# Pre-normalised graph message passing with per-source sums added to node features

A Trainium2 kernel in raw Bass, and a series of changes to it. Each change is traced through the code, then its result is given.

The 12,500 edges form 98 tiles of 128. GpSimd gathers both endpoint rows of each tile, the vector engine computes means and scales, the scalar engine centres and rectifies, and the tensor engine transposes the rows and multiplies them by the weights, with activations and weights each split into a high and a low part. The vector engine builds each message in `zb`, and a matmul with an equality matrix sums messages of equal source over a group of two or three tiles into `agg_ps`. The sums pass through a ring of 52 SBUF slots, and GpSimd adds them by indirect DMA to `out`, into which the sync engine has copied `x`. Every order between engines, and many on one engine, comes from explicit semaphore counts.

## The reference

~~~python
import numpy as np
import jax
import jax.numpy as jnp
def _softmax(x, axis=-1):
    return jax.nn.softmax(x, axis=axis)
def _gelu(x):
    return jax.nn.gelu(x, approximate=True)
def _silu(x):
    return jax.nn.silu(x)
def _sigmoid(x):
    return jax.nn.sigmoid(x)
def _layernorm(x, axis=-1, eps=1e-05):
    m = jnp.mean(x, axis=axis, keepdims=True)
    v = jnp.var(x, axis=axis, keepdims=True)
    return (x - m) / jnp.sqrt(v + eps)
def _scatter_add(tgt, idx, src, axis=0):
    return tgt.at[idx].add(src)
def _segment_sum(src, seg, n):
    return jax.ops.segment_sum(src, seg, n)
kernel_name = 'mk_gnn_preln_d1_gnn_r64_dbebd1'
def setup_inputs(seed: int=0):
    np.random.seed(seed)
    _w = jnp.asarray
    def _rec_inputs():
        import jax
        import jax.numpy as jnp
        _gk = jax.random.key(seed)
        x = -8.776e-05 + 1 * jax.random.normal(jax.random.fold_in(_gk, 1), (50000, 512), jnp.float32)
        src = jax.random.randint(jax.random.fold_in(_gk, 2), (12500,), 0, 50000, jnp.int32)
        dst = jnp.minimum((50000 * jax.random.uniform(jax.random.fold_in(_gk, 3), (12500,)) ** 2.0).astype(jnp.int32), 49999)
        _o = jnp.argsort(dst, stable=True)
        src = src[_o]
        dst = dst[_o]
        return (x, src, dst)
    x, src, dst = _rec_inputs()
    def _L0_gnn_setup():
        import jax, jax.numpy as jnp
        import numpy as np
        N_NODES = 10000
        N_EDGES = 2500
        D_FEAT = 512
        OUT_CH = 512
        key = jax.random.key(seed)
        k1, k2, k3, k4 = jax.random.split(key, 4)
        x = jax.random.normal(k1, (N_NODES, D_FEAT), dtype=jnp.float32)
        edge_index = jax.random.randint(k2, (N_EDGES, 2), 0, N_NODES, dtype=jnp.int64)
        W = jax.random.normal(k3, (OUT_CH, 2 * D_FEAT), dtype=jnp.float32) / np.sqrt(2 * D_FEAT)
        b = jax.random.normal(k4, (OUT_CH,), dtype=jnp.float32) * 0.01
        return {'x': x, 'edge_index': edge_index, 'num_local_nodes': N_NODES, 'W': W, 'b': b}
    _L0_gnn_all = _L0_gnn_setup()
    _L0_gnn_in = {k: v for k, v in _L0_gnn_all.items() if k in ('W', 'b')}
    del _L0_gnn_all
    return {'x': x, 'src': src, 'dst': dst, 'L0_gnn_W': _L0_gnn_in['W'], 'L0_gnn_b': _L0_gnn_in['b']}
def reference(x, src, dst, L0_gnn_W, L0_gnn_b):
    import jax
    import jax.numpy as jnp
    def _L0_gnn_ref(x, edge_index, num_local_nodes, W, b):
        import jax, jax.numpy as jnp
        import numpy as np
        N_NODES = 10000
        N_EDGES = 2500
        D_FEAT = 512
        OUT_CH = 512
        src = edge_index[:, 0]
        tgt = edge_index[:, 1]
        x_i = x[src]
        x_j = x[tgt]
        x_ij = jnp.concatenate([x_i, x_j], axis=1)
        m_ij = jax.nn.relu(x_ij @ W.T + b)
        out = jax.ops.segment_sum(m_ij, src, num_segments=num_local_nodes)
        return out
    edge_index_t = jnp.stack([src, dst], axis=1)
    h = jnp.maximum(_layernorm(x, axis=-1), 0.0)
    x = x + _L0_gnn_ref(h, edge_index_t, 50000, L0_gnn_W, L0_gnn_b)
    return x
_drawn_inputs = setup_inputs
def setup_inputs(seed=0):
    import zlib
    import numpy as np
    out = dict(_drawn_inputs(seed))
    spreads = {}
    factors = {'L0_gnn_b': 8.0}
    for name, (base, spread) in spreads.items():
        noise = np.random.default_rng([zlib.crc32(name.encode()), seed]).standard_normal(out[name].shape)
        drawn = base * np.exp(spread * noise) if base else spread * noise
        out[name] = jnp.asarray(drawn.astype(out[name].dtype))
    for name, factor in factors.items():
        out[name] = (out[name] * factor).astype(out[name].dtype)
    return out
~~~

## The kernel

This version passes the check below.

~~~python
import concourse.bass as bass
from concourse import mybir
from contextlib import ExitStack
def gnn_message_passing_kernel(
    nc: bass.Bass,
    x: bass.AP,
    node_cols: bass.AP,
    src_rows: bass.AP,
    w_chunks: bass.AP,
    bias: bass.AP,
    out: bass.AP,
):
    F32 = mybir.dt.float32
    F32R = mybir.dt.float32r
    I32 = mybir.dt.int32
    ALU = mybir.AluOpType
    ACT = mybir.ActivationFunctionType
    P = 128
    N, D = x.shape
    TILES = node_cols.shape[1] // 2
    OUT = bias.shape[1]
    SIDES = 2
    KD = D // P
    K = SIDES * KD
    EPS = 1e-5
    TRIPLES = 12
    FIRST3 = TILES - 2 - 3 * TRIPLES
    GROUPS = ([(f, 2) for f in range(0, FIRST3, 2)] + [(f, 3) for f in range(FIRST3, TILES - 2, 3)]
              + [(TILES - 2, 2)])
    W_LOADS = 4
    W_POOL = 5
    XS = 8
    RAMP = 4
    RING = 52
    FIRST_ADD = 56
    ROWS = 4
    LANES = 32
    COPY_RUNS = 16
    COPY_ROWS = COPY_RUNS * 25
    COPIES = N // COPY_ROWS
    COPY_SLOTS = 5
    COPY_AHEAD = 3
    SMALL_ROUNDS = 2
    SMALL_PIECE = 5 * D * 4
    assert N % COPY_ROWS == 0 and COPIES % COPY_SLOTS == 0 and TILES % 8 == 2 and RING % 8 == 4 and OUT == D and D == 512
    assert FIRST_ADD <= RING + 4 <= TILES - 12 and FIRST3 >= RING + 4 and FIRST3 % 2 == 0 and TRIPLES % 2 == 0
    ctx = ExitStack()
    with ctx:
        def sb(name, shape, dt):
            return ctx.enter_context(nc.sbuf_tensor(name, shape, dt))
        def ps(name, shape):
            return ctx.enter_context(nc.psum_tensor(name, shape, F32))
        def sem(name):
            return ctx.enter_context(nc.semaphore(name))
        w_hi = sb("w_hi", [P, K, OUT], F32R)
        w_lo = sb("w_lo", [P, K, OUT], F32R)
        bias_bc = sb("bias_bc", [P, OUT], F32)
        node_i = sb("node_i", [P, 2 * TILES], I32)
        src_f = sb("src_f", [P, TILES], F32)
        spare_i = sb("spare_i", [P, 3], I32)
        spare_f = sb("spare_f", [P, 3], F32)
        to_spare = sb("to_spare", [P, TILES], F32)
        identity = sb("identity", [P, P], F32)
        earlier = sb("earlier", [P, 3 * P], F32)
        eps = sb("eps", [P, 1], F32)
        warm = sb("warm", [P, 1], F32)
        add_i = sb("add_i", [P, TILES], I32)
        xg = sb("xg", [P, XS, SIDES, D], F32)
        stats = sb("stats", [P, 2, SIDES, 6], F32)
        mean_var = sb("mean_var", [P, 2, SIDES, 2], F32)
        std = sb("std", [P, 2, SIDES], F32)
        rough = sb("rough", [P, 2, SIDES], F32)
        newton = sb("newton", [P, 3, 2, SIDES], F32)
        rstd = sb("rstd", [P, 2, 2, SIDES], F32)
        neg_mean = sb("neg_mean", [P, 2, SIDES], F32)
        ht_hi = sb("ht_hi", [P, 2, SIDES, KD * P], F32R)
        ht_lo = sb("ht_lo", [P, 2, SIDES, KD * P], F32R)
        row_lanes = sb("row_lanes", [P, ROWS, 2 * P], I32)
        src_row = sb("src_row", [P, 3 * P], I32)
        same = sb("same", [P, 6, P], F32R)
        found = sb("found", [P, 3 * P], F32)
        count = sb("count", [P, 2], F32)
        move = sb("move", [P, 2], F32)
        zb = sb("zb", [P, OUT], F32)
        m_hi = sb("m_hi", [P, 3, OUT], F32R)
        m_lo = sb("m_lo", [P, 3, OUT], F32R)
        ring = sb("ring", [P, RING, OUT], F32)
        ht_ps = [[ps(f"ht_ps{b}{s}", [P, KD * P]) for s in range(SIDES)] for b in range(2)]
        z_ps = [ps(f"z_ps{s}", [P, OUT]) for s in range(SIDES)]
        agg_ps = [ps(f"agg_ps{b}", [P, OUT]) for b in range(2)]
        nodes_loaded = sem("nodes_loaded")
        w_loaded = [sem(f"w_loaded{n}") for n in range(W_LOADS)]
        bias_loaded = sem("bias_loaded")
        copied = [sem(f"copied{j}") for j in range(COPY_SLOTS)]
        consts = sem("consts")
        eps_made = sem("eps_made")
        spare_made = sem("spare_made")
        x_arrived = [sem(f"x_arrived{b}") for b in range(XS)]
        first_arrived = [sem(f"first_arrived{s}") for s in range(SIDES)]
        first_mean = sem("first_mean")
        lanes_made = sem("lanes_made")
        row_arrived = [sem(f"row_arrived{b}") for b in range(ROWS)]
        row_spread = sem("row_spread")
        scattered = sem("scattered")
        src_cast = sem("src_cast")
        w_hi_ready = sem("w_hi_ready")
        w_lo_ready = sem("w_lo_ready")
        w_rest_ready = sem("w_rest_ready")
        stats_done = sem("stats_done")
        var_ready = sem("var_ready")
        std_ready = sem("std_ready")
        rstd_done = sem("rstd_done")
        mean_ready = sem("mean_ready")
        h_ready = sem("h_ready")
        transposed = sem("transposed")
        hi_ready = sem("hi_ready")
        lo_ready = sem("lo_ready")
        half_done = sem("half_done")
        mm_done = sem("mm_done")
        half_scaled = sem("half_scaled")
        biased = sem("biased")
        mhi_ready = sem("mhi_ready")
        mlo_ready = sem("mlo_ready")
        same_ready = sem("same_ready")
        counted = sem("counted")
        moved = sem("moved")
        add_ready = sem("add_ready")
        agg_done = sem("agg_done")
        ring_filled = sem("ring_filled")
        last_filled = sem("last_filled")
        def place(t, b):
            if not isinstance(t, int) or t < FIRST3:
                return b, t - b, 2
            if t >= TILES - 2:
                return 1 - b, t - b, 2
            pos = (t - FIRST3) % 3
            return pos, t - pos, 3
        def sums_before(t, b):
            pos, first, size = place(t, b)
            if isinstance(t, int) and first == 0:
                return 0
            last = place(first - 1, 1)[2] if isinstance(t, int) else 2
            return first - last + min(pos + 1, last)
        block = ctx.enter_context(nc.Block(no_gpsimd_drain=True))
        @block.sync
        def _(sp):
            sp.dma_start(node_i[:, :], node_cols).then_inc(nodes_loaded, 16)
            w_of = w_chunks.rearrange("p (k o) -> p k o", o=OUT)
            for n in range(W_LOADS):
                if n == 2:
                    for side in range(SIDES):
                        sp.wait_ge(first_arrived[side], 16)
                ks = slice(n * K // W_LOADS, (n + 1) * K // W_LOADS)
                sp.dma_start(ring[:, ks, :], w_of[:, ks, :]).then_inc(w_loaded[n], 16)
            sp.dma_start(bias_bc[:, :], bias.to_broadcast([P, OUT])).then_inc(bias_loaded, 16)
            out_runs = out[0:N, :].rearrange("(c a b) d -> c a (b d)", a=COPY_RUNS, c=COPIES)
            x_runs = x.rearrange("(c a b) d -> c a (b d)", a=COPY_RUNS, c=COPIES)
            rounds = COPIES // COPY_SLOTS
            def copy(n, j, piece=None):
                if j >= COPY_AHEAD:
                    sp.wait_ge(copied[j - COPY_AHEAD], 16 * (n + 1))
                elif not (isinstance(n, int) and n == 0):
                    sp.wait_ge(copied[j - COPY_AHEAD + COPY_SLOTS], 16 * n)
                sp.dma_start(out_runs[COPY_SLOTS * n + j], x_runs[COPY_SLOTS * n + j], max_dma_last_dim=piece
                             ).then_inc(copied[j], 16)
            for n in range(SMALL_ROUNDS):
                for j in range(COPY_SLOTS):
                    copy(n, j, SMALL_PIECE)
            with sp.Fori(SMALL_ROUNDS, rounds - 1) as n:
                for j in range(COPY_SLOTS):
                    copy(n, j)
            for j in range(COPY_SLOTS):
                copy(rounds - 1, j, SMALL_PIECE)
            sp.wait_ge(scattered, 16 * TILES)
        @block.gpsimd
        def _(pool):
            def gather_side(t, s):
                b = t % XS
                if s == 0 and t >= RAMP:
                    pool.wait_ge(transposed, SIDES * (max(t - XS, (t - RAMP + 1) // 2) + 1))
                if t == 0 and s == 0:
                    pool.wait_ge(nodes_loaded, 16)
                column = s * TILES + t
                nc.gpsimd.indirect_dma_start(
                    out=xg[:, b, s, :], out_offset=None, in_=x,
                    in_offset=bass.IndirectOffsetOnAxis(ap=node_i[:, column:column + 1], axis=0),
                    bounds_check=last_node, oob_is_err=False
                ).then_inc(first_arrived[s] if t == 0 else x_arrived[b], 16)
            def add(group):
                first, size = GROUPS[group]
                if group == 0:
                    for j in range(COPY_SLOTS):
                        pool.wait_ge(copied[j], 16 * (COPIES // COPY_SLOTS))
                else:
                    pool.wait_ge(scattered, 16 * first)
                if group < len(GROUPS) - 1:
                    pool.wait_ge(add_ready, first + size)
                for t in range(first, first + size):
                    if group == len(GROUPS) - 1:
                        pool.wait_ge(add_ready, t + 1)
                    if t == TILES - 1:
                        pool.wait_ge(last_filled, 1)
                    else:
                        pool.wait_ge(ring_filled, t + 1)
                    nc.gpsimd.indirect_dma_start(
                        out=out, out_offset=bass.IndirectOffsetOnAxis(ap=add_i[:, t:t + 1], axis=0),
                        in_=ring[:, t % RING, :], in_offset=None, bounds_check=last_row,
                        compute_op=ALU.add).then_inc(scattered, 16)
            nc.gpsimd.memset(row_lanes[:, :, :], 0).then_inc(lanes_made, 1)
            last_node = pool.to_reg(N - 1)
            last_row = pool.to_reg(N + 3 * P - 1)
            nc.gpsimd.iota(spare_i[:, :], pattern=[[P, 3]], base=N, channel_multiplier=1).then_inc(spare_made, 1)
            nc.gpsimd.memset(eps[:, :], EPS).then_inc(eps_made, 1)
            pool.wait_ge(consts, 2)
            nc.gpsimd.affine_select(out=identity[:, :], in_=identity[:, :], compare_op=ALU.not_equal, fill=1.0,
                                    base=0, pattern=[[-1, P]], channel_multiplier=1).then_inc(consts, 1)
            nc.gpsimd.affine_select(out=earlier[:, 2 * P:], in_=earlier[:, 2 * P:], compare_op=ALU.is_gt,
                                    fill=0.0, base=0, pattern=[[-1, P]], channel_multiplier=1
                                    ).then_inc(consts, 1)
            for t in range(FIRST_ADD):
                if t == RAMP:
                    for k in range(W_POOL, K):
                        pool.wait_ge(w_hi_ready, k + 1)
                        nc.gpsimd.tensor_tensor(w_lo[:, k, :], ring[:, k, :], w_hi[:, k, :].bitcast(F32),
                                                ALU.subtract).then_inc(w_rest_ready, 1)
                for s in range(SIDES):
                    gather_side(t, s)
            gathered = SIDES * FIRST_ADD
            for group, (first, size) in enumerate(GROUPS):
                add(group)
                if size == 3:
                    wanted = gathered + 3
                else:
                    wanted = SIDES * FIRST_ADD + 2 + group * 17 // 8
                while gathered < min(wanted, SIDES * TILES):
                    gather_side(gathered // SIDES, gathered % SIDES)
                    gathered += 1
        @block.vector
        def _(dve):
            def statistics(t, m):
                b = m % 2
                dve.wait_ge(x_arrived[m], 4 * (t - m) + (0 if m == 0 else 32))
                for s in range(SIDES):
                    nc.vector.bn_stats(stats[:, b, s, :], xg[:, m, s, :]).then_inc(stats_done, 1)
            def aggregate(t, b):
                if isinstance(t, int):
                    dve.wait_ge(stats_done, SIDES * (t + 1))
                for s in range(SIDES):
                    nc.vector.bn_aggr(mean_var[:, b, s, :], stats[:, b, s, :]).then_inc(var_ready, 1)
                dve.wait_ge(var_ready, SIDES * (t + 1))
                nc.vector.tensor_scalar(neg_mean[:, b, :], mean_var[:, b, :, 0], -1.0, None, ALU.mult
                                        ).then_inc(mean_ready, 1)
            def scales(t, q):
                first = t - 1
                dve.wait_ge(std_ready, t + 1)
                nc.vector.reciprocal(rough[:, :, :], std[:, :, :]).then_inc(rstd_done, 2)
                dve.wait_ge(rstd_done, 5 * first + 2)
                nc.vector.scalar_tensor_tensor(out=newton[:, 0, :, :], in0=mean_var[:, :, :, 1], scalar=EPS,
                                               in1=rough[:, :, :], op0=ALU.add, op1=ALU.mult
                                               ).then_inc(rstd_done, 2)
                dve.wait_ge(rstd_done, 5 * first + 4)
                nc.vector.tensor_tensor(newton[:, 1, :, :], newton[:, 0, :, :], rough[:, :, :], ALU.mult
                                        ).then_inc(rstd_done, 2)
                dve.wait_ge(rstd_done, 5 * first + 6)
                nc.vector.tensor_scalar(newton[:, 2, :, :], newton[:, 1, :, :], -0.5, 1.5, ALU.mult, ALU.add
                                        ).then_inc(rstd_done, 2)
                dve.wait_ge(rstd_done, 5 * first + 8)
                nc.vector.tensor_tensor(rstd[:, q, :, :], newton[:, 2, :, :], rough[:, :, :], ALU.mult
                                        ).then_inc(rstd_done, 2)
            def low_parts(t, b):
                for s in range(SIDES):
                    dve.wait_ge(hi_ready, SIDES * t + s + 1)
                    nc.vector.tensor_tensor(ht_lo[:, b, s, :], ht_ps[b][s][:, :], ht_hi[:, b, s, :].bitcast(F32),
                                            ALU.subtract).then_inc(lo_ready, 1)
            def first_half(t, m):
                q, b = m // 2 % 2, m % 2
                dve.wait_ge(rstd_done, 5 * (t - b + 2))
                if not (isinstance(t, int) and t == 0):
                    dve.wait_ge(mlo_ready, t)
                dve.wait_ge(half_done, t + 1)
                nc.vector.scalar_tensor_tensor(out=zb[:, :], in0=z_ps[0][:, :], scalar=rstd[:, q, b, 0:1],
                                               in1=bias_bc[:, :], op0=ALU.mult, op1=ALU.add).then_inc(half_scaled, 1)
            def second_half(t, m):
                q, b = m // 2 % 2, m % 2
                dve.wait_ge(half_scaled, t + 1)
                dve.wait_ge(mm_done, t + 1)
                if not isinstance(t, int):
                    dve.wait_ge(stats_done, SIDES * (t + 4))
                nc.vector.scalar_tensor_tensor(out=zb[:, :], in0=z_ps[1][:, :], scalar=rstd[:, q, b, 1:2],
                                               in1=zb[:, :], op0=ALU.mult, op1=ALU.add).then_inc(biased, 1)
            def same_source(t, m):
                b = m % 2
                pos, first, size = place(t, b)
                if size == 3:
                    if b == 0 or pos == 0:
                        dve.wait_ge(row_arrived[m // 2], 2 * (t - m) + 16)
                    nc.vector.stream_shuffle(src_row[:, pos * P:(pos + 1) * P], row_lanes[:, m // 2, b * P:(b + 1) * P],
                                             [0] * LANES).then_inc(row_spread, 1)
                    dve.wait_ge(row_spread, t + 1)
                elif isinstance(t, int) and t == TILES - 2:
                    dve.wait_ge(row_arrived[m // 2], 2 * (t - m) + 16)
                    for half in range(2):
                        nc.vector.stream_shuffle(src_row[:, half * P:(half + 1) * P],
                                                 row_lanes[:, m // 2, (1 - half) * P:(2 - half) * P], [0] * LANES
                                                 ).then_inc(row_spread, 1)
                    dve.wait_ge(row_spread, t + 2)
                elif b == 0:
                    dve.wait_ge(row_arrived[m // 2], 2 * (t - m) + 16)
                    nc.vector.stream_shuffle(src_row[:, 0:2 * P], row_lanes[:, m // 2, :], [0] * LANES
                                             ).then_inc(row_spread, 2)
                    dve.wait_ge(row_spread, t + 2)
                if not (isinstance(t, int) and t < 2):
                    dve.wait_ge(agg_done, sums_before(t, b))
                width = (pos + 1) * P
                block = pos * (pos + 1) // 2
                row = src_row[:, 0:width]
                mine = src_f[:, bass.ds(t, 1)]
                nc.vector.tensor_scalar(same[:, block:block + pos + 1, :].rearrange("p a j -> p (a j)"), row, mine,
                                        None, ALU.is_equal).then_inc(same_ready, 1)
                nc.vector.scalar_tensor_tensor(out=found[:, 0:width], in0=row, scalar=mine,
                                               in1=earlier[:, 3 * P - width:], op0=ALU.is_equal, op1=ALU.mult,
                                               accum_out=count[:, b:b + 1]).then_inc(counted, 1)
            def lanes(t, b):
                dve.wait_ge(counted, t + 1)
                nc.vector.scalar_tensor_tensor(out=move[:, b:b + 1], in0=count[:, b:b + 1], scalar=0.5,
                                               in1=to_spare[:, bass.ds(t, 1)], op0=ALU.is_gt, op1=ALU.mult
                                               ).then_inc(moved, 1)
                dve.wait_ge(moved, t + 1)
                nc.vector.tensor_tensor(add_i[:, bass.ds(t, 1)], move[:, b:b + 1], src_f[:, bass.ds(t, 1)],
                                        ALU.add).then_inc(add_ready, 1)
            def message_low(t, b):
                pos = place(t, b)[0]
                dve.wait_ge(mhi_ready, t + 1)
                nc.vector.scalar_tensor_tensor(out=m_lo[:, pos, :], in0=zb[:, :], scalar=0.0,
                                               in1=m_hi[:, pos, :].bitcast(F32), op0=ALU.max, op1=ALU.subtract
                                               ).then_inc(mlo_ready, 1)
            def step(s, m):
                b = m % 2
                def has(d):
                    return not isinstance(s, int) or 0 <= s + d < TILES
                if has(2):
                    statistics(s + 2, (m + 2) % XS)
                if has(-1):
                    second_half(s - 1, (m - 1) % XS)
                if has(2):
                    aggregate(s + 2, b)
                if has(-1):
                    same_source(s - 1, (m - 1) % XS)
                if has(1):
                    low_parts(s + 1, 1 - b)
                if has(-1):
                    message_low(s - 1, 1 - b)
                    lanes(s - 1, 1 - b)
                if has(0):
                    first_half(s, m)
                if b == 1 and has(2):
                    scales(s + 2, (m + 1) % XS // 2 % 2)
            nc.vector.memset(identity[:, :], 0.0).then_inc(consts, 1)
            nc.vector.memset(earlier[:, :], 1.0).then_inc(consts, 1)
            dve.wait_ge(nodes_loaded, 16)
            dve.wait_ge(spare_made, 1)
            nc.vector.tensor_copy(src_f[:, :], node_i[:, 0:TILES]).then_inc(src_cast, 1)
            nc.vector.tensor_copy(spare_f[:, :], spare_i[:, :]).then_inc(src_cast, 1)
            dve.wait_ge(src_cast, 2)
            for b in range(2):
                nc.vector.scalar_tensor_tensor(out=to_spare[:, b:FIRST3:2], in0=src_f[:, b:FIRST3:2], scalar=-1.0,
                                               in1=spare_f[:, b:b + 1].to_broadcast([P, FIRST3 // 2]),
                                               op0=ALU.mult, op1=ALU.add).then_inc(src_cast, 1)
            for b in range(3):
                nc.vector.scalar_tensor_tensor(out=to_spare[:, FIRST3 + b:TILES - 2:3],
                                               in0=src_f[:, FIRST3 + b:TILES - 2:3], scalar=-1.0,
                                               in1=spare_f[:, b:b + 1].to_broadcast([P, TRIPLES]),
                                               op0=ALU.mult, op1=ALU.add).then_inc(src_cast, 1)
            nc.vector.scalar_tensor_tensor(out=to_spare[:, TILES - 2:], in0=src_f[:, TILES - 2:], scalar=-1.0,
                                           in1=spare_f[:, 0:2], op0=ALU.mult, op1=ALU.add).then_inc(src_cast, 1)
            def w_low_parts(first, end):
                for k in range(first, end):
                    dve.wait_ge(w_hi_ready, k + 1)
                    nc.vector.tensor_tensor(w_lo[:, k, :], ring[:, k, :], w_hi[:, k, :].bitcast(F32),
                                            ALU.subtract).then_inc(w_lo_ready, 1)
            def first_moments(s, mean_sem):
                dve.wait_ge(first_arrived[s], 16)
                nc.vector.bn_stats(stats[:, 0, s, :], xg[:, 0, s, :]).then_inc(stats_done, 1)
                dve.wait_ge(stats_done, s + 1)
                nc.vector.bn_aggr(mean_var[:, 0, s, :], stats[:, 0, s, :]).then_inc(var_ready, 1)
                dve.wait_ge(var_ready, s + 1)
                nc.vector.tensor_scalar(neg_mean[:, 0, s:s + 1], mean_var[:, 0, s, 0:1], -1.0, None, ALU.mult
                                        ).then_inc(mean_sem, 1)
            def first_low_part(s):
                dve.wait_ge(hi_ready, s + 1)
                nc.vector.tensor_tensor(ht_lo[:, 0, s, :], ht_ps[0][s][:, :], ht_hi[:, 0, s, :].bitcast(F32),
                                        ALU.subtract).then_inc(lo_ready, 1)
            first_moments(0, first_mean)
            first_moments(1, mean_ready)
            w_low_parts(0, 2)
            first_low_part(0)
            w_low_parts(2, 3)
            first_low_part(1)
            w_low_parts(3, KD)
            statistics(1, 1)
            aggregate(1, 1)
            w_low_parts(KD, W_POOL)
            scales(1, 0)
            dve.wait_ge(bias_loaded, 16)
            dve.wait_ge(consts, 4)
            dve.wait_ge(src_cast, 8)
            for s in range(0, 3):
                step(s, s)
            rounds = (FIRST3 - 2) // XS
            with dve.Fori(3, 3 + XS * (rounds - 1) + 1, XS) as s:
                for d in range(XS):
                    step(s + d, (3 + d) % XS)
            for s in range(3 + XS * rounds, TILES + 1):
                step(s, s % XS)
            dve.wait_ge(agg_done, TILES)
            nc.vector.tensor_copy(ring[:, (TILES - 1) % RING, :], agg_ps[0][:, :]).then_inc(last_filled, 1)
        @block.scalar
        def _(act):
            def load_row(t, slot):
                act.dma_start(row_lanes[0::LANES, slot, :],
                              src_rows[0:1, bass.ds(t * P, 2 * P)].to_broadcast([P // LANES, 2 * P])
                              ).then_inc(row_arrived[slot], 16)
            def w_high_parts(first, end):
                for k in range(first, end):
                    if k % (K // W_LOADS) == 0:
                        act.wait_ge(w_loaded[k // (K // W_LOADS)], 16)
                    nc.scalar.copy(w_hi[:, k, :], ring[:, k, :]).then_inc(w_hi_ready, 1)
            def high_parts(t, b):
                for s in range(SIDES):
                    act.wait_ge(transposed, SIDES * t + s + 1)
                    if s == 0 and not (isinstance(t, int) and t < 2):
                        act.wait_ge(mm_done, t - 1)
                    nc.scalar.copy(ht_hi[:, b, s, :], ht_ps[b][s][:, :]).then_inc(hi_ready, 1)
            def centre(t, m):
                b = m % 2
                act.wait_ge(mean_ready, t + 1)
                for s in range(SIDES):
                    nc.scalar.activation(xg[:, m, s, :], xg[:, m, s, :], ACT.Relu, bias=neg_mean[:, b, s:s + 1]
                                         ).then_inc(h_ready, 1)
            def deviations(t):
                act.wait_ge(var_ready, SIDES * (t + 1))
                nc.scalar.activation(std[:, :, :], mean_var[:, :, :, 1], ACT.Sqrt, bias=eps[:, :]
                                     ).then_inc(std_ready, 2)
            def message_high(t, b):
                act.wait_ge(biased, t + 1)
                if not (isinstance(t, int) and t < 2):
                    act.wait_ge(agg_done, sums_before(t, b))
                nc.scalar.activation(m_hi[:, place(t, b)[0], :], zb[:, :], ACT.Relu).then_inc(mhi_ready, 1)
            def store_sum(t, bank, again):
                act.wait_ge(agg_done, t + 1)
                slot = t - RING if again else t
                nc.scalar.copy(ring[:, bass.ds(slot, 1), :].rearrange("p a o -> p (a o)"), agg_ps[bank][:, :]
                               ).then_inc(ring_filled, 1)
            def store_pair(t, again):
                if again:
                    act.wait_ge(scattered, 16 * (t - RING) + 32)
                for b in range(2):
                    store_sum(t + b, b, again)
            def step(s, m, again=False):
                b = m % 2
                def has(d):
                    return not isinstance(s, int) or 0 <= s + d < TILES
                triple = isinstance(s, int) and FIRST3 <= s - 4 < TILES - 2 and (s - 4 - FIRST3) % 3 == 0
                if triple:
                    act.wait_ge(scattered, 16 * (s - 1 - RING))
                    store_sum(s - 4, 0, True)
                    store_sum(s - 3, 1, True)
                    if s == TILES - 1:
                        store_sum(s - 2, 0, True)
                if has(1):
                    high_parts(s + 1, 1 - b)
                if has(-1):
                    message_high(s - 1, 1 - b)
                if has(2):
                    if b == 1:
                        deviations(s + 2)
                    centre(s + 2, (m + 2) % XS)
                if triple and s < TILES - 1:
                    store_sum(s - 2, 0, True)
                if b and has(-3) and place(s - 3, 0)[2] == 2:
                    store_pair(s - 3, again)
                if b and has(-3) and has(2 * ROWS - 2):
                    act.wait_ge(counted, s - 1)
                    load_row(s + 2 * ROWS - 3, (m - 3) % XS // 2)
            act.wait_ge(lanes_made, 1)
            for pair in range(ROWS):
                load_row(2 * pair, pair)
            act.wait_ge(eps_made, 1)
            nc.scalar.activation(warm[:, :], eps[:, :], ACT.Sqrt)
            w_high_parts(0, KD)
            def first_centre(s, mean_sem):
                act.wait_ge(mean_sem, 1)
                nc.scalar.activation(xg[:, 0, s, :], xg[:, 0, s, :], ACT.Relu, bias=neg_mean[:, 0, s:s + 1]
                                     ).then_inc(h_ready, 1)
            def first_high_part(s):
                act.wait_ge(transposed, s + 1)
                nc.scalar.copy(ht_hi[:, 0, s, :], ht_ps[0][s][:, :]).then_inc(hi_ready, 1)
            first_centre(0, first_mean)
            first_centre(1, mean_ready)
            first_high_part(0)
            first_high_part(1)
            w_high_parts(KD, K)
            deviations(1)
            centre(1, 1)
            for s in range(0, 3):
                step(s, s)
            with act.Fori(3, RING - XS, XS) as s:
                for d in range(XS):
                    step(s + d, (3 + d) % XS)
            for s in range(RING - 1, RING + 3):
                step(s, s % XS)
            rounds = (FIRST3 - RING - 2) // XS
            if rounds:
                with act.Fori(RING + 3, RING + 3 + XS * (rounds - 1) + 1, XS) as s:
                    for d in range(XS):
                        step(s + d, (RING + 3 + d) % XS, again=True)
            for s in range(RING + 3 + XS * rounds, TILES):
                step(s, s % XS, again=True)
            act.wait_ge(scattered, 16 * (TILES - RING))
            store_sum(TILES - 2, 1, True)
            step(TILES, TILES % XS, again=True)
        @block.tensor
        def _(pe):
            def transposes(t, m):
                b = m % 2
                for s in range(SIDES):
                    pe.wait_ge(h_ready, SIDES * t + s + 1)
                    if not (isinstance(t, int) and t < 2):
                        pe.wait_ge(lo_ready, SIDES * (t - 2) + s + 1)
                    for k in range(KD):
                        last = nc.tensor.transpose(ht_ps[b][s][:, k * P:(k + 1) * P],
                                                   xg[:, m, s, k * P:(k + 1) * P], identity[:, :])
                    last.then_inc(transposed, 1)
            def products(t, b, sides=(0, 1)):
                for s in sides:
                    if not (isinstance(t, int) and t == 0):
                        pe.wait_ge(half_scaled if s == 0 else biased, t)
                    early = isinstance(t, int) and t == 0
                    pe.wait_ge(hi_ready if early else lo_ready, SIDES * t + s + 1)
                    for k in range(KD):
                        c = s * KD + k
                        hi = ht_hi[:, b, s, k * P:(k + 1) * P]
                        lo = ht_lo[:, b, s, k * P:(k + 1) * P]
                        if early:
                            pe.wait_ge(w_hi_ready, c + 1)
                        nc.tensor.matmul(z_ps[s][:, :], hi, w_hi[:, c, :], start=(k == 0), stop=False)
                        if early:
                            if c < W_POOL:
                                pe.wait_ge(w_lo_ready, c + 1)
                            else:
                                pe.wait_ge(w_rest_ready, c - W_POOL + 1)
                        nc.tensor.matmul(z_ps[s][:, :], hi, w_lo[:, c, :], start=False, stop=False)
                        if early and k == 0:
                            pe.wait_ge(lo_ready, s + 1)
                        last = nc.tensor.matmul(z_ps[s][:, :], lo, w_hi[:, c, :], start=False, stop=(k == KD - 1))
                    last.then_inc(half_done if s == 0 else mm_done, 1)
            def sum_of(bank, terms):
                for n, (blk, pos) in enumerate(terms):
                    nc.tensor.matmul(agg_ps[bank][:, :], same[:, blk, :], m_hi[:, pos, :], start=(n == 0), stop=False)
                    last = nc.tensor.matmul(agg_ps[bank][:, :], same[:, blk, :], m_lo[:, pos, :], start=False,
                                            stop=(n == len(terms) - 1))
                last.then_inc(agg_done, 1)
            def sums_of_pair(t):
                pe.wait_ge(same_ready, t + 2)
                if not isinstance(t, int) or t >= 2:
                    pe.wait_ge(ring_filled, t)
                pe.wait_ge(mlo_ready, t + 2)
                sum_of(0, ((0, 0), (1, 1)))
                sum_of(1, ((2, 1),))
            def first_sums_of_triple(t):
                pe.wait_ge(same_ready, t + 3)
                pe.wait_ge(ring_filled, t)
                pe.wait_ge(mlo_ready, t + 3)
                sum_of(0, ((0, 0), (1, 1), (3, 2)))
                sum_of(1, ((2, 1), (4, 2)))
            def last_sum_of_triple(t):
                pe.wait_ge(ring_filled, t + 1)
                sum_of(0, ((5, 2),))
            def first_of_last_pair(t):
                pe.wait_ge(same_ready, t + 1)
                pe.wait_ge(ring_filled, t)
                pe.wait_ge(mlo_ready, t + 1)
                sum_of(1, ((2, 1),))
                nc.tensor.matmul(agg_ps[0][:, :], same[:, 1, :], m_hi[:, 1, :], start=True, stop=False)
                nc.tensor.matmul(agg_ps[0][:, :], same[:, 1, :], m_lo[:, 1, :], start=False, stop=False)
            def second_of_last_pair(t):
                pe.wait_ge(same_ready, t + 1)
                pe.wait_ge(mhi_ready, t + 1)
                nc.tensor.matmul(agg_ps[0][:, :], same[:, 0, :], m_hi[:, 0, :], start=False, stop=False)
                pe.wait_ge(mlo_ready, t + 1)
                nc.tensor.matmul(agg_ps[0][:, :], same[:, 0, :], m_lo[:, 0, :], start=False, stop=True
                                 ).then_inc(agg_done, 1)
            def step(s, m, pair=None, triple=None, rest=None, between=None):
                b = m % 2
                def has(d):
                    return not isinstance(s, int) or 0 <= s + d < TILES
                if has(1):
                    transposes(s + 1, (m + 1) % XS)
                if rest:
                    last_sum_of_triple(s - 4)
                if between:
                    products(s, b, (0,))
                    first_sums_of_triple(s - 3)
                    products(s, b, (1,))
                elif has(0):
                    products(s, b)
                if pair:
                    sums_of_pair(s - 2)
                if triple:
                    first_sums_of_triple(s - 3)
            pe.wait_ge(consts, 4)
            transposes(0, 0)
            products(0, 0, (0,))
            transposes(1, 1)
            products(0, 0, (1,))
            products(1, 1, (0,))
            transposes(2, 2)
            products(1, 1, (1,))
            step(2, 2, pair=True)
            rounds = (FIRST3 - 2) // XS
            with pe.Fori(3, 3 + XS * (rounds - 1) + 1, XS) as s:
                for d in range(XS):
                    step(s + d, (3 + d) % XS, pair=d % 2 == 1)
            for s in range(3 + XS * rounds, TILES - 1):
                in_triples = FIRST3 < s
                step(s, s % XS, pair=s % 2 == 0 and s <= FIRST3,
                     triple=in_triples and s > FIRST3 + 2 and (s - FIRST3) % 3 == 0 and s < TILES - 2,
                     between=s == TILES - 2,
                     rest=in_triples and s > FIRST3 + 3 and (s - FIRST3) % 3 == 1)
            last_sum_of_triple(TILES - 5)
            products(TILES - 1, 1, (0,))
            first_of_last_pair(TILES - 2)
            products(TILES - 1, 1, (1,))
            second_of_last_pair(TILES - 1)
def kernel(x, src, dst, L0_gnn_W, L0_gnn_b):
    import numpy as np
    import concourse.bacc as bacc
    from concourse import mybir as mb
    from concourse.bass_utils import run_bass_kernel_spmd
    x, src, dst, w, b = (np.asarray(a) for a in (x, src, dst, L0_gnn_W, L0_gnn_b))
    n, d = x.shape
    edges = src.shape[0]
    tiles = -(-edges // 128)
    pad = tiles * 128 - edges
    src_pad = np.concatenate([src, np.full(pad, n, src.dtype)]).reshape(tiles, 128)
    dst_pad = np.concatenate([dst, np.full(pad, 0, dst.dtype)]).reshape(tiles, 128)
    arrays = {
        "x": np.ascontiguousarray(x),
        "node_cols": np.ascontiguousarray(np.concatenate([src_pad.T, dst_pad.T], axis=1)),
        "src_rows": np.ascontiguousarray(src_pad.reshape(1, -1)),
        "w_chunks": np.ascontiguousarray(w.T.reshape(-1, 128, w.shape[0]).transpose(1, 0, 2).reshape(128, -1)),
        "bias": np.ascontiguousarray(b.reshape(1, -1)),
    }
    nc = bacc.Bacc("TRN2", target_bir_lowering=False, num_devices=1, dynamic_dma_scratch_size=8192)
    args = [nc.dram_tensor(name, a.shape, mb.dt.from_np(a.dtype), kind="ExternalInput").ap()
            for name, a in arrays.items()]
    out = nc.dram_tensor("out", (n + 384, d), mb.dt.float32, kind="ExternalOutput").ap()
    gnn_message_passing_kernel(nc, *args, out)
    result = run_bass_kernel_spmd(nc, [arrays], core_ids=[0])
    return result.results[0]["out"][:n]
~~~

## The check

Each version is built for the chip and then run in the instruction-level simulator with its race detector on. The run must end, and the outputs must be finite and agree with the reference within bounds. A version can fail by a data race (a PSUM bank conflict among them), a semaphore race, a deadlock, NaN or inf, wrong values, a read of memory that it has not written, or a refusal by the build. The simulator fills memory that was never written with NaN and refuses most reads of bytes that still belong to an earlier tile.

## Change 1, to the kernel above

~~~diff
--- before.py
+++ after.py
@@ -275,8 +275,6 @@
             def first_half(t, m):
                 q, b = m // 2 % 2, m % 2
                 dve.wait_ge(rstd_done, 5 * (t - b + 2))
-                if not (isinstance(t, int) and t == 0):
-                    dve.wait_ge(mlo_ready, t)
                 dve.wait_ge(half_done, t + 1)
                 nc.vector.scalar_tensor_tensor(out=zb[:, :], in0=z_ps[0][:, :], scalar=rstd[:, q, b, 0:1],
                                                in1=bias_bc[:, :], op0=ALU.mult, op1=ALU.add).then_inc(half_scaled, 1)
@@ -535,23 +533,22 @@
                 for s in sides:
                     if not (isinstance(t, int) and t == 0):
                         pe.wait_ge(half_scaled if s == 0 else biased, t)
-                    early = isinstance(t, int) and t == 0
-                    pe.wait_ge(hi_ready if early else lo_ready, SIDES * t + s + 1)
+                    pe.wait_ge(hi_ready, SIDES * t + s + 1)
                     for k in range(KD):
                         c = s * KD + k
                         hi = ht_hi[:, b, s, k * P:(k + 1) * P]
                         lo = ht_lo[:, b, s, k * P:(k + 1) * P]
-                        if early:
+                        if isinstance(t, int) and t == 0:
                             pe.wait_ge(w_hi_ready, c + 1)
                         nc.tensor.matmul(z_ps[s][:, :], hi, w_hi[:, c, :], start=(k == 0), stop=False)
-                        if early:
+                        if isinstance(t, int) and t == 0:
                             if c < W_POOL:
                                 pe.wait_ge(w_lo_ready, c + 1)
                             else:
                                 pe.wait_ge(w_rest_ready, c - W_POOL + 1)
                         nc.tensor.matmul(z_ps[s][:, :], hi, w_lo[:, c, :], start=False, stop=False)
-                        if early and k == 0:
-                            pe.wait_ge(lo_ready, s + 1)
+                        if k == 0:
+                            pe.wait_ge(lo_ready, SIDES * t + s + 1)
                         last = nc.tensor.matmul(z_ps[s][:, :], lo, w_hi[:, c, :], start=False, stop=(k == KD - 1))
                     last.then_inc(half_done if s == 0 else mm_done, 1)
             def sum_of(bank, terms):
~~~

The change drops the `mlo_ready` wait from `first_half`, and makes `products` start every tile on `hi_ready`, waiting for `lo_ready` just before the first product that reads `ht_lo`. Two things are to be checked: whether `message_high` and `message_low` have finished reading `zb` before `first_half` overwrites it, and whether every matmul that reads `ht_lo` follows the `lo_ready` count of its own tile and side.

`message_low(s - 1, 1 - b)` waits for `mhi_ready` at `t + 1`, so the scalar engine's `message_high` of that tile has read `zb` before it starts. `lanes(s - 1, 1 - b)` comes next in `step`: its `move` instruction is queued behind `message_low` and increments `moved` once per tile, and `dve.wait_ge(moved, t + 1)` awaits it. The Trainium skill's page "PSUM — Partial Sum Buffer" calls the VectorE queue strict FIFO, so a completed `move` means a completed `message_low`. `first_half(s, m)` stands after that wait, so both reads of `zb` are over. In step 0 `has(-1)` is false and nothing has read `zb`.

`hi_ready` and `lo_ready` each rise once per side, in tile order, so `SIDES * t + s + 1` covers the tile and side in hand. At `k == 0` the two matmuls with `hi` read `ht_hi`, which the `hi_ready` wait covers, and no `ht_lo`. The `lo_ready` wait follows, then the first matmul with `lo`. The `lo` matmuls of `k` 1 to 3 come later on the same stream, so all four are behind the count.

Verdict: it passes the check.

Result: the version passed the check.

## Change 2, to the kernel above

~~~diff
--- before.py
+++ after.py
@@ -521,9 +521,12 @@
             step(TILES, TILES % XS, again=True)
         @block.tensor
         def _(pe):
-            def transposes(t, m):
+            def idle_products(count, width):
+                for n in range(count):
+                    nc.tensor.matmul(agg_ps[0][:, 0:width], identity[:, :], earlier[:, 0:width], start=True, stop=True)
+            def transposes(t, m, sides=(0, 1)):
                 b = m % 2
-                for s in range(SIDES):
+                for s in sides:
                     pe.wait_ge(h_ready, SIDES * t + s + 1)
                     if not (isinstance(t, int) and t < 2):
                         pe.wait_ge(lo_ready, SIDES * (t - 2) + s + 1)
@@ -609,7 +612,11 @@
                 if triple:
                     first_sums_of_triple(s - 3)
             pe.wait_ge(consts, 4)
-            transposes(0, 0)
+            idle_products(6, 3 * P)
+            transposes(0, 0, (0,))
+            idle_products(2, P)
+            transposes(0, 0, (1,))
+            idle_products(2, P)
             products(0, 0, (0,))
             transposes(1, 1)
             products(0, 0, (1,))
~~~

The change adds matmuls of `identity` and `earlier` into `agg_ps[0]` before and around the two sides of `transposes(0, 0)`, which are now issued separately. Two things are to be checked: whether the values left in `agg_ps[0]` are discarded before any sum counted by `agg_done` is read, and whether `identity` and `earlier` are final over all columns when `idle_products` first reads them.

The added matmuls carry no `then_inc`, so `agg_done` stays 0 through all ten. The first sum into that bank is `sum_of(0, ((0, 0), (1, 1)))`, reached from `step(2, 2, pair=True)`. Its first matmul has `start=(n == 0)` and writes `agg_ps[0][:, :]`, all 512 columns. The Trainium skill's page "PSUM — Partial Sum Buffer" says matmuls complete in program order, and that the first of a group clears its whole 2 KiB bank's written-bits and overwrites. `agg_ps[0]` fills exactly one bank, so the idle values vanish there and `ht_ps` and `z_ps` are untouched. `store_sum` reads the bank only after `agg_done` at `t + 1`.

`consts` has four producers: two vector memsets over every column, then two GpSimd selects behind `pool.wait_ge(consts, 2)`. `pe.wait_ge(consts, 4)` thus means all four are complete. The width `3 * P` is the full width of `earlier`, and no later line writes either tensor. The split `transposes` still awaits `h_ready` 1 and 2 and raises `transposed` once per side, and `idle_products` adds no wait.

Verdict: it passes the check.

Result: the version passed the check.

## Change 3, on top of change 1

~~~diff
--- before.py
+++ after.py
@@ -348,9 +348,10 @@
                     low_parts(s + 1, 1 - b)
                 if has(-1):
                     message_low(s - 1, 1 - b)
-                    lanes(s - 1, 1 - b)
                 if has(0):
                     first_half(s, m)
+                if has(-1):
+                    lanes(s - 1, 1 - b)
                 if b == 1 and has(2):
                     scales(s + 2, (m + 1) % XS // 2 % 2)
             nc.vector.memset(identity[:, :], 0.0).then_inc(consts, 1)
~~~

The change moves `lanes(s - 1, 1 - b)` in the vector engine's `step` from directly after `message_low` to after `first_half`. Two things are to be checked: whether `message_low` is known to have finished reading `zb` when `first_half` writes it, and whether the `half_done` count that now precedes `lanes` can be reached without the `add_ready` increment that `lanes` gives.

In vector step 1, `message_low(0)` reads `zb` and `first_half(1)`, now queued directly behind it, overwrites `zb`. `first_half` awaits `rstd_done` at 10, reached by `scales(1, 0)` before any step. It also awaits `half_done` at 2, from `products(1, 1, (0,))`, whose own waits are `half_scaled` 1, `hi_ready` 3 and `lo_ready` 3; the vector work behind these belongs to step 0 or earlier. Of the vector engine's waits on itself up to that write, the one that covers the latest instruction is `row_spread` in `same_source(0)`, on an instruction ahead of `message_low`.

The wait on `moved`, which in the version it starts from stood between the read and the write, now follows both. The vector block never awaits `mlo_ready`. The Trainium skill's page "VectorE: DVE Perf Modes" says the flush between two operations is no data-visibility fence. No count awaited before the write reports `message_low` finished, so the write to `zb` races with its read.

`add_ready` is awaited only by GpSimd's `add`. In step 1, `half_done` needs tile 1, gathered before the first `add`, so that place is free of a circle there.

Verdict: it fails with a data race.

Result: the version failed with a data race.

~~~text
RaceCondition: Single-core race (core 0)
WRITE(zb) without proper synchronization with prior op READ(zb) which is DVE instruction #53, but this WRITE is only synchronized with DVE instructions through #48.
Prior Instruction I-837 : DVE TensorScalarPtr wait:S[mhi_ready]>=1 out=[dt.float32r@m_lo_set:[[1536, 128], [1, 512]]] in=[dt.float32@zb_set:[[512, 128], [1, 512]], 0, dt.float32@m_hi_set:[[1536, 128], [1, 512]]] op0=AluOpType.max reverse0=False op1=AluOpType.subtract reverse1=False apply_transpose=False is_tensor_scalar_addr=False is_scalar_tensor_tensor=True is_tensor_tensor_scan=False negate_second_output=False  update:S[mlo_ready]++1
[cut]
~~~
